# A change to a kernel

A Trainium2 kernel in raw Bass. Each change is traced through the code before it is run; then its result is given, and at the end why.

## The kernel

This version passes the check below. Parts that the changes do not touch are left out, as marked.

~~~python
import concourse.bass as bass
from concourse import mybir
from contextlib import ExitStack
def gnn_two_layer_kernel(nc: bass.Bass, A: dict, out: bass.AP, debug=False):
    F32 = mybir.dt.float32
    I32 = mybir.dt.int32
    BF16 = mybir.dt.bfloat16
    ALU = mybir.AluOpType
    ACT = mybir.ActivationFunctionType
    X_AXIS = mybir.AxisListType.X
    ds = bass.ds
    P = 128
    N, D = A["x"].shape
    E = A["src"].shape[0]
    H = A["edge_attr_8"].shape[1]
    DH = D // H
    NRBF = A["edge_attr_20"].shape[1]
    C = A["L1_gnn_W_in2f_s"].shape[0]
    FD = A["L0_gnn_W1"].shape[1]
    KT = D // P
    FT = FD // P
    NT = -(-N // P)
    NP = NT * P
    NH = NP // 2
    ROWS = [min(P, N - P * t) for t in range(NT)]
    TILE_PIECES = sum(1 + (r % 16 > 0) for r in ROWS)
# ... lines 27 to 46 stand in the diff
    LOG2 = 0.6931471805599453
    Y0 = (4.0 * 3.141592653589793) ** -0.5
    Y1 = (3.0 / (4.0 * 3.141592653589793)) ** 0.5
    RC = C ** -0.5
    R2F = (2 * C) ** -0.5
    NCOMP = 8
# ... lines 53 to 59 stand in the diff
            return ctx.enter_context(nc.sbuf_tensor(name, shape, dt))
        def dram(name, shape, dt=F32):
# ... lines 62 to 68 stand in the diff
            def carve(width, dt=F32, parts=P):
                words = width if dt != BF16 else width // 2
                a = tensor[0:parts, at[0]:at[0] + words]
                at[0] += words
                assert at[0] <= tensor.shape[1], (at[0], tensor.shape)
                return a if dt == F32 else a.bitcast(dt)
# ... lines 75 to 78 left out
        BIG = sb("BIG", [P, KT * NP + 2 * FT * D])
        HT, PART1, PART2 = BIG[:, 0:KT * NP], BIG[:, KT * NP:KT * NP + FT * D], BIG[:, KT * NP + FT * D:]
        ARENA = sb("ARENA", [P, FT * NP])
# ... lines 82 to 91 left out
        W1_PIECES, W2_PIECES = FD // D, 6
        carve = region(PART2[:, 0:PACK1_AT])
        raw0 = carve(2 * EC * H, parts=EP).rearrange("p (a c h) -> p a c h", a=2, h=H)
        raw_r = carve(EC * 3, parts=EP).rearrange("p (c i) -> p c i", i=3)
        rsq = carve(EC * 3, parts=EP).rearrange("p (c i) -> p c i", i=3)
        rnorm = carve(EC * 2, parts=EP).rearrange("p (a c) -> p a c", a=2)
# ... lines 98 to 124 stand in the diff
        xin, xin_t, xst = gelu_t[:, 0:4, :], gelu_t[:, 4:8, :], gelu_t[:, 8:12, :]
        assert C == P
        carve = region(HN)
        M = carve(2 * 2 * 9 * HF).rearrange("p (w u m f) -> p w u m f", w=2, u=2, m=9)
        carve = region(H0)
        xg = carve(4 * 2 * 4 * HF).rearrange("p (w u j f) -> p w u j f", w=4, u=2, j=4)
        hs = carve(2 * 2 * P).rearrange("p (w n) -> p w n", w=2)
        carve = region(PART2)
# ... lines 133 to 136 left out
        carve = region(ARENA)
        agg1 = carve(NT * NCOMP * C).rearrange("p (t m f) -> p t m f", t=NT, m=NCOMP)
        s_z = carve(NP)
        s_e = carve(NP)
# ... lines 141 to 169 stand in the diff
        ones = sb("ones", [P, P])
        tri = sb("tri", [P, P])
# ... lines 172 to 176 left out
        minus_pen = sb("minus_pen", [P, 1])
# ... lines 178 to 181 left out
        wf1 = sb("wf1", [NRBF, C])
        bf1 = sb("bf1", [C, 1])
        wf2 = sb("wf2", [P, 2, 4 * HF])
# ... lines 185 to 197 stand in the diff
            return PS[:, b:b + 2, :].rearrange("p b n -> p (b n)")
# ... lines 199 to 201 left out
        def pieces(rows):
            whole = rows - rows % 16
            return [(a, b) for a, b in ((0, whole), (whole, rows)) if a < b]
        sems = {}
        def S(name):
            if name not in sems:
                sems[name] = ctx.enter_context(nc.semaphore(name))
            return sems[name]
# ... lines 210 to 216 left out
        class LoopChain:
# ... lines 218 to 221 left out
            def __call__(self, ins):
                self.n += 1
                ins.then_inc(self.sem, 1)
                self.eng.wait_ge(self.sem, self.base + self.i * self.per + self.n)
            def mark(self, ins):
                self.n += 1
                ins.then_inc(self.sem, 1)
                return self.base + self.i * self.per + self.n
        def turns(eng, body, ring, n):
            def step(first, k, i):
# ... lines 232 to 244 stand in the diff
            return PS[:, 2 * j:2 * j + 2, 0:NH]
        def s_pair(u, j):
# ... lines 247 to 252 stand in the diff
        block = ctx.enter_context(nc.Block())
        @block.sync
        def _(sp):
            for j, name in enumerate(("dst", "src")):
                for a, b in pieces(EP):
                    sp.dma_start(keyi[a:b, j, :], A[name].rearrange("(p c) -> p c", p=EP)[a:b, :]).then_inc(S("ld_keys"), 16)
            for j, name in enumerate(("edge_attr_8", "edge_attr_8_n2")):
                for a, b in pieces(EP):
                    sp.dma_start(raw0[a:b, j, :, :],
                                 A[name].rearrange("(p c) h -> p c h", p=EP)[a:b, :, :]).then_inc(S("ld_bias"), 16)
            def fill(k):
# ... lines 264 to 299 left out
            sp.dma_start(WO[:, :, :], A["L0_gnn_Wo"].rearrange("(k p) n -> p k n", p=P)).then_inc(S("ld_wo"), 16)
            def reload(k):
                sp.wait_ge(S(f"scattered{k}"), 16 * EC)
                sp.dma_start(slots[k][:, :, :],
                             slots_dram[k][:, :].rearrange("(p c) w -> p c w", p=P)).then_inc(S(f"ld_slots{k}"), 16)
            reload(0)
            sp.wait_ge(S("st_v"), 16 * TILE_PIECES)
            for j, name in enumerate(("L0_gnn_bo", "L0_gnn_b2")):
                sp.dma_start(brow[:, j * D:(j + 1) * D], A[name].rearrange("(a n) -> a n", a=1).to_broadcast([P, D])
# ... lines 309 to 320 stand in the diff
                at = slice(f * W2_EARLY // W2_PIECES, (f + 1) * W2_EARLY // W2_PIECES)
                sp.dma_start(w2[:, at, :], w2_dram[:, at, :]).then_inc(S("ld_w2a"), 16)
            reload(1)
            sp.dma_start(w2[:, W2_EARLY:, :], w2_dram[:, W2_EARLY:, :]).then_inc(S("ld_w2b"), 16)
            for t in range(NT):
                sp.wait_ge(S("x_rows"), t + 1)
# ... lines 327 to 337 left out
        def _(pool):
# ... lines 339 to 341 left out
            pool.memset(slots0[:, :, 0:1], -1.0).then_inc(S("dummy"), 1)
            pool.memset(zer[:, :], 0.0).then_inc(S("consts"), 1)
            pool.memset(eps[:, :], EPS).then_inc(S("consts"), 1)
            pool.memset(ones[:, :], 1.0).then_inc(S("consts"), 1)
            link(pool.memset(ident[:, :], 0.0))
            pool.affine_select(out=ident[:, :], in_=ident[:, :], compare_op=ALU.not_equal, fill=1.0, base=0,
                               pattern=[[-1, P]], channel_multiplier=1).then_inc(S("consts"), 1)
            link(pool.memset(tri[:, :], 1.0))
            pool.affine_select(out=tri[:, :], in_=tri[:, :], compare_op=ALU.is_gt, fill=0.0, base=0,
# ... lines 351 to 358 stand in the diff
                for c in range(EC):
# ... lines 360 to 371 left out
            pool.affine_select(out=ident_b[:, :], in_=ident_b[:, :], compare_op=ALU.not_equal, fill=1.0, base=0,
                               pattern=[[-1, P]], channel_multiplier=1)
            for u in range(4):
# ... lines 375 to 386 stand in the diff
                pool.indirect_dma_start(out=logit[:, c, :], out_offset=None, in_=s_table[:, :],
                                        in_offset=bass.IndirectOffsetOnAxis(ap=gidx[:, 2, c:c + 1], axis=0)
                                        ).then_inc(S(f"s_in{k % 4}"), 16)
            pool.wait_ge(S("ld_b2rows"), 32)
# ... lines 391 to 397 stand in the diff
                                        in_offset=bass.IndirectOffsetOnAxis(ap=gidx[:, 0, c:c + 1], axis=0)
                                        ).then_inc(S(f"v_in{c % VR}"), 16)
            scatter_edges(1, W1)
            pool.wait_ge(S("slots_ready"), 2)
# ... lines 402 to 416 left out
        def _(act):
# ... lines 418 to 447 left out
            for n, b in enumerate(QK_ORDER):
                act.wait_ge(S("qk_mm"), n + 1)
                act.activation(qk_t[:, b, :].rearrange("p (a n) -> p a n", a=2),
# ... lines 451 to 479 stand in the diff
            for n, (what, t) in enumerate(WO_STEPS):
# ... lines 481 to 487 left out
                else:
                    for k in range(KT):
                        ins = act.activation(dst[:, k, :], block_t[:, k, :], ACT.Identity,
                                             scale=lnp[:, 2, k:k + 1], bias=lnp[:, 3, k:k + 1])
                ins.then_inc(S("tr_sb"), 1)
            for f in range(FT):
                act.wait_ge(S("w1_mm"), f + 1)
                act.activation(gelu_t[:, f, :].rearrange("p (a n) -> p a n", a=2),
                               PS[:, 4 + 2 * (f % 2):6 + 2 * (f % 2), 0:NH], ACT.Gelu,
                               bias=b1col[:, f:f + 1]).then_inc(S("gelu"), 1)
# ... lines 498 to 521 left out
            for half in range(2):
# ... lines 523 to 525 left out
                def filters_out(n, w):
                    act.wait_ge(S("w_mm"), n + base + 1)
                    act.wait_ge(S("m_done"), n + base + 1)
                    for u in range(2):
                        ins = act.activation(wcut[:, w, u, :, :].rearrange("p b f -> p (b f)"),
                                             PS[:, 5 + w, u * 4 * HF:(u + 1) * 4 * HF], ACT.Identity,
                                             scale=slots1[:, ds(n * 2 + u, 1), 2])
# ... lines 533 to 556 left out
            act.activation(s_e[:, :], s_t[:, :], ACT.Ln, bias=1.0).then_inc(S("s_ln"), 1)
        @block.vector
        def _(dve):
            link = Chain(dve, "dve_chain")
            for name in ("msg_done", "agg_mm", "m_done", "w_sb", "agg1_mm"):
                dve.sem_inc(S(name), 2)
            dve.wait_ge(S("consts"), 1)
            dve.wait_ge(S("ld_keys"), 32 * EDGE_PIECES)
# ... lines 565 to 576 stand in the diff
                dve.sem_inc(S("counts"), 1)
                if k == 0:
                    link(dve.tensor_copy(out=keyf[:, 1, :], in_=keyi[:, 1, :]))
# ... lines 580 to 617 stand in the diff
            dve.sem_inc(S("packed"), 1)
            dve.wait_ge(S("consts"), 7)
# ... lines 620 to 643 left out
            dve.wait_ge(S("ld_r"), 32 * EDGE_PIECES)
# ... lines 645 to 650 stand in the diff
            dve.wait_ge(S("rnorm_done"), 1)
# ... lines 652 to 655 left out
            dve.sem_inc(S("packed"), 1)
# ... lines 657 to 663 left out
            for t in range(NT):
                dve.wait_ge(S("v0_mm"), t + 1)
                if t >= 4:
                    dve.wait_ge(S("st_v"), 16 * 4)
# ... lines 668 to 679 stand in the diff
                dve.wait_ge(S(f"st_s{b}"), stored_s(max(range(b, SU, 3))))
# ... lines 681 to 699 stand in the diff
                lg = logit[:, 4 * k:4 * k + 4, :]
# ... lines 701 to 704 left out
                parts = [lg3[:, w, :, part * H:(part + 1) * H] for part in range(3)]
# ... lines 706 to 709 left out
                dve.tensor_copy(out=parts[2], in_=lg_rest).then_inc(S("split"), 1)
            def chunk_max(c):
                dve.wait_ge(S("mask_t"), c + 1)
# ... lines 713 to 746 stand in the diff
                    dve.wait_ge(S("agg_mm"), c + 3 - MR)
                dve.tensor_scalar(O[:, m, :], iota_n[:, :], local[:, 0, ds(c, 1)], None, ALU.is_equal
                                  ).then_inc(S("oh2_done"), 1)
                dve.wait_ge(S(f"v_in{v}"), i * 16 + 16)
                dve.tensor_tensor(out=msgs[:, m, :].rearrange("p (h d) -> p h d", h=H),
# ... lines 752 to 758 stand in the diff
                                          op0=ALU.is_equal, op1=ALU.add))
            link(dve.reciprocal(den[:, 0, :], den[:, 1, :]))
            for t in range(NT):
                dve.tensor_tensor(out=hn[:, t, :].rearrange("p (h d) -> p h d", h=H),
                                  in0=PS[:, t, :].rearrange("p (h d) -> p h d", h=H),
                                  in1=den[:, 0, t * H:(t + 1) * H].unsqueeze(2).to_broadcast([P, H, DH]),
                                  op=ALU.mult).then_inc(S("att_sb"), 1)
# ... lines 766 to 921 left out
            for t in range(NT):
# ... lines 923 to 928 left out
                dve.sem_inc(S("out_rows"), 1)
        @block.tensor
        def _(pe):
# ... lines 932 to 939 stand in the diff
                pe.wait_ge(S(ready), NT)
# ... lines 941 to 961 left out
            for u in range(SU):
                t, a = u // 2, u % 2
                for j in range(KT):
                    if u:
                        pe.wait_ge(S("s_sb") if j % 2 else S("s_sb_a"), 2 * (u - 1) + j // 2 + 1)
                    for z in range(2):
                        rows = slice(z * DH, (z + 1) * DH)
# ... lines 969 to 981 left out
            def transpose_quad(k):
                w = k % 2
# ... lines 984 to 1006 stand in the diff
            def load_tiles(c, n, key):
                _, tiles = nc.values_load_multi_w_load_instructions(
# ... lines 1009 to 1013 left out
            pe.wait_ge(S("edge_consts"), 1)
# ... lines 1015 to 1047 stand in the diff
                    load_tiles(c, VR, 0)
                tile = turn_tiles[v]
                pe.wait_ge(S("msg_done"), c + 3)
                pe.matmul(PS[:, ds(tile, 1), :].rearrange("p a n -> p (a n)"), O[:, m, :], msgs[:, m, :],
                          start=False, stop=False)
# ... lines 1053 to 1059 stand in the diff
                for k in range(KT):
# ... lines 1061 to 1141 left out
            pe.wait_ge(S("tiles"), 2)
# ... lines 1143 to 1219 left out
~~~

## The check

Each version is built for the chip and then run in the instruction-level simulator with its race detector on. The run must end, and the outputs must be finite and agree with the reference within bounds. A version can fail by a data race, a semaphore race, a deadlock, NaN or inf, wrong values, a read of memory that it has not written, or a refusal by the build. The simulator fills memory that was never written with NaN and refuses most reads of bytes that still belong to an earlier tile.

## Change 1, to the kernel above

~~~diff
--- before.py
+++ after.py
@@ -27,20 +27,25 @@
     EP = next(p for p in range(P, 0, -1) if E % p == 0)
     EC = E // EP
     EDGE_PIECES = 1 + (EP % 16 > 0)
-    CH = (E + NT * (P - 1)) // P
-    CH += -CH % 4
-    SLOTS = CH * P
+    TW = (P // 2, P)
+    NB = tuple(-(-N // w) for w in TW)
+    CHS = tuple((lambda n: n + -n % 4)((E + b * (P - 1)) // P) for b in NB)
+    CH0, CH = CHS
+    PAIRS = CH0 // 2
+    NBM = max(NB)
     W0 = 3 + H
     W1 = 6 + NRBF
     HF = C // 2
     G4 = 4
     GB = 3
-    QB = 21
+    QB = 15
+    MXB = -(-PAIRS // QB)
     QUADS = CH // 4
+    QUADS0 = CH0 // 4
     WARM = 20
     SU = 2 * NT
-    MR = 3
-    VR = 6
+    MR = 4
+    VR = 8
     ZB = CH // (G4 * GB)
     PENALTY = 1e30
     EPS = 1e-5
@@ -53,7 +58,7 @@
     COMP_SCALE = [Y0 * RC * R2F, Y1 * RC * R2F * 3 ** -0.5] + [Y0 * RC * R2F] * 3 + [Y1 * RC * R2F] * 3
     SL = 8
     SG = EC // SL
-    assert CH % VR == 0 and VR % MR == 0 and MR <= 4 and EC % (2 * SL) == 0 and CH % (G4 * GB) == 0 and CH % QB == 0 and CH % G4 == 0 and QB * 3 * H <= 512 and D == 4 * C
+    assert CH0 % VR == 0 and VR % MR == 0 and MR <= 4 and CH0 % 4 == 0 and CH % (G4 * GB) == 0 and CH % G4 == 0 and QB * 3 * H <= 512 and MXB <= 3 and D == 4 * C
     ctx = ExitStack()
     with ctx:
         def sb(name, shape, dt=F32):
@@ -62,7 +67,7 @@
             return nc.dram_tensor(name, shape, dt, kind="ExternalOutput" if debug else "Internal")
         s_table = dram("s_table", [N * N, H])
         v_table = dram("v_table", [N, D])
-        slots_dram = [dram("slots0_dram", [SLOTS, W0]), dram("slots1_dram", [SLOTS, W1])]
+        slots_dram = [dram("slots0_dram", [CH0 * P, W0]), dram("slots1_dram", [CH * P, W1])]
         x_table = [dram(f"x_table{h}", [N, 4 * HF]) for h in range(2)]
         def region(tensor):
             at = [0]
@@ -98,27 +103,27 @@
         pack = [carve(EC * W0, parts=EP).rearrange("p (c w) -> p c w", w=W0),
                 PART2[0:EP, PACK1_AT:].rearrange("p (c w) -> p c w", w=W1)]
         keyf = carve(2 * EC, parts=EP).rearrange("p (k c) -> p k c", k=2)
-        ge = carve((NT + 1) * EC, parts=EP).rearrange("p (t c) -> p t c", c=EC)
-        in_b = carve(NT * EC, parts=EP).rearrange("p (t c) -> p t c", c=EC)
-        cum = carve(NT * EC, parts=EP).rearrange("p (t c) -> p t c", c=EC)
+        ge = carve((NBM + 1) * EC, parts=EP).rearrange("p (t c) -> p t c", c=EC)
+        in_b = carve(NBM * EC, parts=EP).rearrange("p (t c) -> p t c", c=EC)
+        cum = carve(NBM * EC, parts=EP).rearrange("p (t c) -> p t c", c=EC)
         carve = region(PART2[:, 0:PACK1_AT])
-        OTb = carve(SLOTS, BF16)
+        OTb = carve(PAIRS * P, BF16)
         carve = region(ARENA)
         qk_t = carve(2 * KT * NP).rearrange("p (b n) -> p b n", b=2 * KT)
         s_buf = [carve(NH * H), carve(NH * H), HN[:, :]]
         vg = ARENA[:, 0:VR * D].rearrange("p (v n) -> p v n", v=VR)
         assert VR * D <= NT * D + 4 * D and NH * H == NT * D
         carve = region(ARENA[:, NT * D + 7 * D:NT * D + 10 * D])
-        one_hots = carve(2 * 4 * P, BF16).rearrange("p (w u n) -> p w u n", w=2, u=4)
-        pen = carve(2 * 4 * P, BF16).rearrange("p (w n) -> p w n", w=2)
+        one_hots = carve(2 * 2 * P, BF16).rearrange("p (w i n) -> p w i n", w=2, i=2)
+        pen = carve(2 * 2 * P, BF16).rearrange("p (w n) -> p w n", w=2)
         lg3 = carve(2 * 4 * 32, BF16).rearrange("p (w u k) -> p w u k", w=2, u=4)
         lg_t = carve(2 * P, BF16).rearrange("p (w n) -> p w n", w=2)
         lg_rest = carve(4 * H).rearrange("p (u h) -> p u h", u=4)
         msgs = ARENA[:, NT * D + 4 * D:NT * D + (4 + MR) * D].rearrange("p (m n) -> p m n", m=MR)
         v_st = PART1[:, KT * 3 * D:].rearrange("p (u n) -> p u n", u=4)
-        new_tile = ARENA[:, NT * D + 6 * D + 2 * H * P:][:, 0:2 * H * CH].rearrange("p (w n) -> p w n", w=2)
-        assert 2 * H * CH <= 4 * D
-        h_t = BIG[:, 0:SLOTS]
+        new_tile = ARENA[:, NT * D + 6 * D + 2 * H * P:][:, 0:2 * H * PAIRS].rearrange("p (w n) -> p w n", w=2)
+        assert 2 * H * PAIRS <= 4 * D
+        h_t = BIG[:, 0:CH * P]
         carve = region(HN)
         ft = carve(2 * G4 * P).rearrange("p (r n) -> p r n", r=2)
         zln = [carve(GB * G4 * P), H0[:, 0:GB * G4 * P]]
@@ -141,29 +146,39 @@
         s_t = carve(NP)
         v_t = carve(3 * NP).rearrange("p (i n) -> p i n", i=3)
         keyi = sb("keyi", [EP, 2, EC], I32)
-        zer = sb("zer", [P, CH])
-        small = sb("small", [P, 2, 4, NT])
-        small_i = sb("small_i", [P, 2, NT], I32)
-        start = sb("start", [P, 2, NT])
-        offs = sb("offs", [P, 2, NT])
+        zer = sb("zer", [P, CH0])
+        small = sb("small", [P, 2, 4, NBM])
+        small_i = sb("small_i", [P, 2, NBM], I32)
+        start = sb("start", [P, 2, NBM])
+        offs = sb("offs", [P, 2, NBM])
         pos = sb("pos", [EP, 2, EC], I32)
-        iota_c = sb("iota_c", [P, CH])
+        iota_c = sb("iota_c", [P, CH0])
+        iota_m = sb("iota_m", [P, CH0])
         iota_n = sb("iota_n", [P, P])
-        tilef = sb("tilef", [P, 2, CH])
-        tilei = sb("tilei", [P, 2, CH], I32)
-        slots0 = sb("slots0", [P, CH, W0])
+        tilef = sb("tilef", [P, 2, CH0])
+        tile_p = sb("tile_p", [P, CH0])
+        tilei = sb("tilei", [P, 2, CH0], I32)
+        slots0 = sb("slots0", [P, CH0, W0])
         slots1 = sb("slots1", [P, CH, W1])
         slots = [slots0, slots1]
-        local = sb("local", [P, 2, CH])
-        gidx = sb("gidx", [P, 3, CH], I32)
-        logit = sb("logit", [P, CH, H])
+        local = sb("local", [P, 2, CH0])
+        local_w = sb("local_w", [P, CH0])
+        gidx = sb("gidx", [P, 3, CH0], I32)
+        logit = sb("logit", [P, CH0, H])
         head_of = sb("head_of", [P, H], BF16)
-        pick = sb("pick", [P, H, P], BF16)
+        pick = sb("pick", [P, 2, H, P], BF16)
+        half_of = sb("half_of", [P, 2, 2], BF16)
+        head_half = sb("head_half", [P, 2, 2, H], BF16)
+        swap = sb("swap", [P, P])
+        apart = sb("apart", [P, 1])
         iota_b = sb("iota_b", [P, P], BF16)
         qk_bias = sb("qk_bias", [P, 2 * KT])
-        cmax = sb("cmax", [P, H, CH])
-        mc = sb("mc", [P, H, CH])
-        mc3 = sb("mc3", [P, CH, 3, H], BF16)
+        cmax_all = sb("cmax_all", [P, 4 * C])
+        cmax = cmax_all[:, 0:H * PAIRS].rearrange("p (h c) -> p h c", h=H)
+        mc_all = sb("mc_all", [P, 4 * C])
+        mc = mc_all[:, 0:H * PAIRS].rearrange("p (h c) -> p h c", h=H)
+        assert H * PAIRS <= 4 * C
+        mc3 = sb("mc3", [P, PAIRS, 3, H], BF16)
         O = sb("O", [P, 4, P])
         ident_b = sb("ident_b", [P, P], BF16)
         ident = sb("ident", [P, P])
@@ -185,13 +200,13 @@
         BROWS = 65
         bf2 = sb("bf2", [BROWS, 2, 4 * HF], BF16)
         ones_b = sb("ones_b", [BROWS, P], BF16)
-        wfr = mc[:, :, :].rearrange("p h c -> p (h c)")[:, 0:4 * C]
+        wfr = mc_all[:, :]
         zero_w = sb("zero_w", [P, 512], BF16)
         win = sb("win", [P, 2, C])
         w1sv = sb("w1sv", [P, 2, 2, C])
         w2sv = sb("w2sv", [P, 2, C])
-        bfraw = cmax[0:1, :, :].rearrange("p h c -> p (h c)")[:, 0:4 * C]
-        bf2_part = cmax[0:1, :, :].rearrange("p h c -> p (h c)").bitcast(BF16)[:, 0:4 * C]
+        bfraw = cmax_all[0:1, :]
+        bf2_part = cmax_all[0:1, :].bitcast(BF16)[:, 0:4 * C]
         bf2_rest = brow[0:1, 2 * D:2 * D + 4 * C]
         PS = ctx.enter_context(nc.psum_tensor("PS", [P, 8, 512], F32))
         def pair(b):
@@ -232,13 +247,13 @@
                 body(first + k, k % ring, i + k // ring)
             for k in range(n):
                 step(0, k, 0)
-            with eng.Fori(1, CH // n - 1) as j:
+            with eng.Fori(1, CH0 // n - 1) as j:
                 for k in range(n):
                     step(j * n, k, j * (n // ring))
             for k in range(n):
-                step(CH - n, k, (CH - n) // ring)
+                step(CH0 - n, k, (CH0 - n) // ring)
         def within(c, back=0, ahead=0):
-            return not isinstance(c, int) or (c - back >= 0 and c + ahead < CH)
+            return not isinstance(c, int) or (c - back >= 0 and c + ahead < CH0)
         QK_ORDER = [b for j in range(KT) for b in (j, KT + j)]
         QK_BANKS = (4, 6, 2)
         def s_psum(u, j):
@@ -247,6 +262,14 @@
             return s_buf[u % 3].rearrange("p (n h) -> p h n", h=H)[:, 2 * j:2 * j + 2, :]
         def stored_s(u):
             return 16 * sum(1 + (ROWS[w // 2] % 16 > 0) for w in range(u % 3, u + 1, 3))
+        def half_col(i, z):
+            return half_of[:, i, z:z + 1]
+        def mx_rows(n):
+            b, z = n // 2, n % 2
+            p0, p1 = QB * b, min(QB * (b + 1), PAIRS)
+            return logit[:, 2 * p0 + z:2 * p1:2, :]
+        def mx_banks(n):
+            return (6, 7, 4, 5, 2, 3)[n]
         WO_STEPS = [("att", 0), ("att", 1), ("att", 2), ("norm", 0), ("att", 3), ("norm", 1), ("att", 4),
                     ("norm", 2), ("norm", 3), ("norm", 4)]
         assert NT == 5
@@ -309,12 +332,12 @@
                              ).then_inc(S("ld_b2rows"), 16)
             for n in range(KT * W1_PIECES):
                 k, at = n // W1_PIECES, slice(n % W1_PIECES * D, (n % W1_PIECES + 1) * D)
-                sp.wait_ge(S("max_done"), (n + 1) * CH // (KT * W1_PIECES + 1))
+                sp.wait_ge(S("max_done"), (n + 1) * PAIRS // (KT * W1_PIECES + 1))
                 sp.dma_start(w1[:, k, at], A["L0_gnn_W1"][k * P:(k + 1) * P, at]).then_inc(S("ld_w1"), 16)
-            sp.wait_ge(S("exp_done"), CH // QB)
+            sp.wait_ge(S("exp_done"), 2 * MXB)
             sp.dma_start(wfr, A["L1_gnn_Wf2"][:, 0:4 * C]).then_inc(S("ld_wf2"), 16)
             sp.dma_start(bfraw, A["L1_gnn_bf2"][0:4 * C].rearrange("(a n) -> a n", a=1)).then_inc(S("ld_wf2"), 16)
-            sp.wait_ge(S("mx_mm"), CH)
+            sp.wait_ge(S("mx_mm"), PAIRS)
             w2_dram = A["L0_gnn_W2"].rearrange("(f p) n -> p f n", p=P)
             for f in range(W2_PIECES):
                 sp.wait_ge(S("w1_mm"), f + 1)
@@ -351,8 +374,12 @@
                                pattern=[[1, P]], channel_multiplier=-1).then_inc(S("consts"), 1)
             pool.iota(iota_n[:, :], pattern=[[1, P]], base=0, channel_multiplier=0,
                       allow_small_or_imprecise_dtypes=True).then_inc(S("consts"), 1)
-            pool.iota(iota_c[:, :], pattern=[[1, CH]], base=0, channel_multiplier=0,
-                      allow_small_or_imprecise_dtypes=True).then_inc(S("consts"), 1)
+            pool.iota(iota_c[:, :], pattern=[[1, CH0]], base=0, channel_multiplier=0,
+                      allow_small_or_imprecise_dtypes=True)
+            for z in range(2):
+                ins = pool.iota(iota_m[:, z:CH0:2], pattern=[[1 - 2 * z, PAIRS]], base=z * (CH0 - 1), channel_multiplier=0,
+                                allow_small_or_imprecise_dtypes=True)
+            ins.then_inc(S("consts"), 1)
             def scatter_edges(k, w):
                 pool.wait_ge(S("packed"), k + 1)
                 pool.wait_ge(S(f"filled{k}"), 16)
@@ -375,12 +402,21 @@
                 for part in range(3):
                     link(pool.affine_select(out=head_of[:, :], in_=head_of[:, :], compare_op=ALU.not_equal, fill=1.0,
                                             base=-32 * u - H * part, pattern=[[-1, H]], channel_multiplier=1))
+            link(pool.memset(half_of[:, :, :], 0.0))
+            for i in range(2):
+                for z in range(2):
+                    a = 64 * i + 32 * z
+                    link(pool.memset(half_of[a:a + 32, i, z:z + 1], 1.0))
+            link(pool.memset(swap[:, :], 0.0))
+            for d in (P // 2, -P // 2):
+                link(pool.affine_select(out=swap[:, :], in_=swap[:, :], compare_op=ALU.not_equal, fill=1.0, base=d,
+                                        pattern=[[-1, P]], channel_multiplier=1))
             pool.sem_inc(S("edge_consts"), 1)
             scatter_edges(0, W0)
-            pool.wait_ge(S("slots_ready"), 1)
+            pool.wait_ge(S("pairs_ready"), 1)
             for b in range(3):
                 pool.wait_ge(S(f"st_s{b}"), stored_s(max(range(b, SU, 3))))
-            for c in range(CH):
+            for c in range(CH0):
                 k = c // 4
                 if c % 4 == 0 and k >= 4:
                     pool.wait_ge(S(f"s_in{k % 4}"), 64 * (k // 4))
@@ -391,7 +427,8 @@
             pool.tensor_tensor(out=h0, in0=h0, in1=brow[:, 0:D].unsqueeze(1).to_broadcast([P, NT, D]), op=ALU.add
                                ).then_inc(S("res_bo"), 1)
             pool.wait_ge(S("st_v"), 16 * TILE_PIECES)
-            for c in range(CH):
+            pool.wait_ge(S("slots_ready"), 1)
+            for c in range(CH0):
                 if c >= VR:
                     pool.wait_ge(S("msg_done"), c - VR + 3)
                 pool.indirect_dma_start(out=vg[:, c % VR, :], out_offset=None, in_=v_table[:, :],
@@ -451,29 +488,32 @@
                                PS[:, QK_BANKS[n % 3]:QK_BANKS[n % 3] + 2, 0:NH], ACT.Identity, bias=qk_bias[:, b:b + 1],
                                scale=float(D) ** -0.5 if b < KT else 1.0).then_inc(S("qk_sb"), 1)
             act.wait_ge(S("edge_consts"), 1)
-            act.activation(pick[:, :, :], head_of[:, :].unsqueeze(2).to_broadcast([P, H, P]), ACT.Copy
-                           ).then_inc(S("pick_done"), 1)
+            act.wait_ge(S("head_half"), 1)
+            for i in range(2):
+                for z in range(2):
+                    ins = act.activation(pick[:, i, :, z * P // 2:(z + 1) * P // 2],
+                                         head_half[:, i, z, :].unsqueeze(2).to_broadcast([P, H, P // 2]), ACT.Copy)
+            ins.then_inc(S("pick_done"), 1)
             for u in range(SU):
                 if u >= 3:
                     act.wait_ge(S(f"st_s{u % 3}"), stored_s(u - 3))
                 for j in range(0, KT, 2):
                     act.wait_ge(S("s_mm"), KT * u + j + 1)
                     act.activation(s_pair(u, j), s_psum(u, j), ACT.Copy).then_inc(S("s_sb_a"), 1)
-            for k in range(QUADS):
+            for k in range(QUADS0):
                 w = k % 2
                 act.wait_ge(S("ot_ps"), k + 1)
-                act.activation(OTb[:, 4 * k * P:4 * (k + 1) * P], PS[:, 4 + w, :], ACT.Copy).then_inc(S("ot_b"), 1)
+                act.activation(OTb[:, 2 * k * P:2 * (k + 1) * P], PS[:, 4 + w, 0:2 * P], ACT.Copy).then_inc(S("ot_b"), 1)
                 if k >= 2:
-                    act.wait_ge(S("mask_t"), 4 * (k - 1))
-                act.activation(pen[:, w, :], PS[:, 4 + w, :], ACT.Identity, bias=minus_pen[:, :], scale=PENALTY
+                    act.wait_ge(S("mask_t"), 2 * (k - 1))
+                act.activation(pen[:, w, :], PS[:, 4 + w, 0:2 * P], ACT.Identity, bias=minus_pen[:, :], scale=PENALTY
                                ).then_inc(S("pen_done"), 1)
                 act.wait_ge(S("lgt_ps"), k + 1)
                 act.activation(lg_t[:, w, :], PS[:, 6 + w, 0:P], ACT.Copy).then_inc(S("lgt_sb"), 1)
             link(act.activation(std[:, 0:1], eps[:, :], ACT.Exp))
-            for b in range(CH // QB):
-                act.wait_ge(S("shifted"), b + 1)
-                act.activation(logit[:, QB * b:QB * (b + 1), :], logit[:, QB * b:QB * (b + 1), :], ACT.Exp
-                               ).then_inc(S("exp_done"), 1)
+            for n in range(2 * MXB):
+                act.wait_ge(S("shifted"), n + 1)
+                act.activation(mx_rows(n), mx_rows(n), ACT.Exp).then_inc(S("exp_done"), 1)
             def sqrt_tile(k, t):
                 act.wait_ge(S(f"ln{k}_stats"), t + 1)
                 act.activation(std[:, t:t + 1], mv[:, t, 1:2], ACT.Sqrt, bias=eps[:, :]).then_inc(S(f"ln{k}_std"), 1)
@@ -565,12 +605,13 @@
             def bucket(k):
                 link(dve.tensor_copy(out=keyf[:, k, :], in_=keyi[:, k, :]))
                 dve.memset(ge[:, 0, :], 1.0)
-                link(dve.memset(ge[:, NT, :], 0.0))
-                for t in range(1, NT):
-                    ins = dve.tensor_scalar(ge[:, t, :], keyf[:, k, :], float(P * t), None, ALU.is_ge)
+                nb = NB[k]
+                link(dve.memset(ge[:, nb, :], 0.0))
+                for t in range(1, nb):
+                    ins = dve.tensor_scalar(ge[:, t, :], keyf[:, k, :], float(TW[k] * t), None, ALU.is_ge)
                 link(ins)
-                link(dve.tensor_tensor(out=in_b, in0=ge[:, 0:NT, :], in1=ge[:, 1:NT + 1, :], op=ALU.subtract))
-                for t in range(NT):
+                link(dve.tensor_tensor(out=in_b[:, 0:nb, :], in0=ge[:, 0:nb, :], in1=ge[:, 1:nb + 1, :], op=ALU.subtract))
+                for t in range(nb):
                     ins = dve.tensor_tensor_scan(out=cum[:, t, :], data0=in_b[:, t, :], data1=zer[0:EP, 0:EC],
                                                  initial=0.0, op0=ALU.add, op1=ALU.add)
                 link(ins)
@@ -580,38 +621,50 @@
                     link(dve.scalar_tensor_tensor(out=pack[0].bitcast(I32)[:, :, 2], in0=keyf[:, 0, :], scalar=float(N),
                                                   in1=keyf[:, 1, :], op0=ALU.mult, op1=ALU.add))
                 dve.wait_ge(S("prefix"), k + 1)
-                link(dve.tensor_copy(out=small[:, k, 0:2, :], in_=PS[:, 0, 0:2 * NT].rearrange("p (a t) -> p a t", a=2)))
+                link(dve.tensor_copy(out=small[:, k, 0:2, 0:nb], in_=PS[:, 0, 0:2 * nb].rearrange("p (a t) -> p a t", a=2)))
                 dve.sem_inc(S("prefix_sb"), 1)
-                link(dve.tensor_scalar(small[:, k, 2, :], small[:, k, 1, :], float(P - 1), None, ALU.add))
-                link(dve.tensor_copy(out=small_i[:, k, :], in_=small[:, k, 2, :]))
-                link(dve.tensor_scalar(small_i[:, k, :], small_i[:, k, :], 7, None, ALU.arith_shift_right))
-                link(dve.tensor_copy(out=small[:, k, 3, :], in_=small_i[:, k, :]))
+                link(dve.tensor_scalar(small[:, k, 2, 0:nb], small[:, k, 1, 0:nb], float(P - 1), None, ALU.add))
+                link(dve.tensor_copy(out=small_i[:, k, 0:nb], in_=small[:, k, 2, 0:nb]))
+                link(dve.tensor_scalar(small_i[:, k, 0:nb], small_i[:, k, 0:nb], 7, None, ALU.arith_shift_right))
+                link(dve.tensor_copy(out=small[:, k, 3, 0:nb], in_=small_i[:, k, 0:nb]))
                 link(dve.memset(start[:, k, 0:1], 0.0))
-                link(dve.tensor_tensor_scan(out=start[:, k, 1:NT], data0=small[:, k, 3, 0:NT - 1],
-                                            data1=zer[:, 0:NT - 1], initial=0.0, op0=ALU.add, op1=ALU.add))
-                link(dve.scalar_tensor_tensor(out=offs[:, k, :], in0=start[:, k, :], scalar=float(P),
-                                              in1=small[:, k, 0, :], op0=ALU.mult, op1=ALU.add))
-                link(dve.tensor_scalar(offs[:, k, :], offs[:, k, :], -1.0, None, ALU.add))
-                for t in range(NT):
+                link(dve.tensor_tensor_scan(out=start[:, k, 1:nb], data0=small[:, k, 3, 0:nb - 1],
+                                            data1=zer[:, 0:nb - 1], initial=0.0, op0=ALU.add, op1=ALU.add))
+                link(dve.scalar_tensor_tensor(out=offs[:, k, 0:nb], in0=start[:, k, 0:nb], scalar=float(P),
+                                              in1=small[:, k, 0, 0:nb], op0=ALU.mult, op1=ALU.add))
+                link(dve.tensor_scalar(offs[:, k, 0:nb], offs[:, k, 0:nb], -1.0, None, ALU.add))
+                for t in range(nb):
                     ins = dve.scalar_tensor_tensor(out=ge[:, t, :], in0=cum[:, t, :], scalar=offs[0:EP, k, t:t + 1],
                                                    in1=in_b[:, t, :], op0=ALU.add, op1=ALU.mult)
                 link(ins)
-                link(dve.tensor_reduce(out=cum[:, 0, :], in_=ge[:, 0:NT, :].rearrange("p t c -> p c t"),
+                link(dve.tensor_reduce(out=cum[:, 0, :], in_=ge[:, 0:nb, :].rearrange("p t c -> p c t"),
                                        axis=X_AXIS, op=ALU.add))
                 link(dve.tensor_copy(out=pos[:, k, :], in_=cum[:, 0, :]))
                 link(dve.tensor_scalar(pos[:, k, :], pos[:, k, :], 7, None, ALU.arith_shift_right))
                 link(dve.tensor_copy(out=cum[:, 1, :], in_=pos[:, k, :]))
-                link(dve.tensor_scalar(cum[:, 1, :], cum[:, 1, :], float(1 - P * CH), None, ALU.mult))
-                link(dve.scalar_tensor_tensor(out=pos[:, k, :], in0=cum[:, 0, :], scalar=float(CH), in1=cum[:, 1, :],
+                at, col = cum[:, 1, :], cum[:, 1, :]
+                link(dve.scalar_tensor_tensor(out=cum[:, 0, :], in0=at, scalar=float(-P), in1=cum[:, 0, :],
+                                              op0=ALU.mult, op1=ALU.add))
+                if k == 0:
+                    col = cum[:, 2, :]
+                    link(dve.tensor_scalar(col, at, -2.0, float(2 * CH0 - 1), ALU.mult, ALU.add))
+                    link(dve.scalar_tensor_tensor(out=col, in0=at, scalar=2.0, in1=col, op0=ALU.mult, op1=ALU.min))
+                link(dve.scalar_tensor_tensor(out=pos[:, k, :], in0=cum[:, 0, :], scalar=float(CHS[k]), in1=col,
                                               op0=ALU.mult, op1=ALU.add))
                 dve.tensor_copy(out=pack[k][:, :, 0], in_=keyf[:, k, :])
                 link(dve.tensor_copy(out=pack[k].bitcast(I32)[:, :, 1], in_=keyi[:, 1 - k, :]))
             def chunk_tiles(k):
-                link(dve.tensor_scalar(tilef[:, k, :], iota_c[:, :], start[:, k, 1:2], None, ALU.is_ge))
-                for t in range(2, NT):
-                    link(dve.scalar_tensor_tensor(out=tilef[:, k, :], in0=iota_c[:, :], scalar=start[:, k, t:t + 1],
+                chunk = iota_c if k else iota_m
+                link(dve.tensor_scalar(tilef[:, k, :], chunk[:, :], start[:, k, 1:2], None, ALU.is_ge))
+                for t in range(2, NB[k]):
+                    link(dve.scalar_tensor_tensor(out=tilef[:, k, :], in0=chunk[:, :], scalar=start[:, k, t:t + 1],
                                                   in1=tilef[:, k, :], op0=ALU.is_ge, op1=ALU.add))
-                dve.tensor_copy(out=tilei[:, k, :], in_=tilef[:, k, :]).then_inc(S("tiles"), 1)
+                if k == 0:
+                    link(dve.tensor_copy(out=tilei[:, 0, :], in_=tilef[:, 0, :]))
+                    link(dve.tensor_scalar(tilei[:, 0, :], tilei[:, 0, :], 1, None, ALU.arith_shift_right))
+                    dve.tensor_copy(out=tile_p[:, :], in_=tilei[:, 0, :]).then_inc(S("tiles"), 1)
+                else:
+                    dve.tensor_copy(out=tilei[:, k, :], in_=tilef[:, k, :]).then_inc(S("tiles"), 1)
             bucket(0)
             dve.wait_ge(S("ld_bias"), 32 * EDGE_PIECES)
             link(dve.tensor_tensor(out=pack[0][:, :, 3:W0], in0=raw0[:, 0, :, :], in1=raw0[:, 1, :, :], op=ALU.add))
@@ -645,6 +698,11 @@
             link(dve.tensor_tensor(out=rsq, in0=raw_r, in1=raw_r, op=ALU.mult))
             link(dve.tensor_reduce(out=rnorm[:, 0, :], in_=rsq, axis=X_AXIS, op=ALU.add))
             dve.sem_inc(S("rsq_done"), 1)
+            dve.wait_ge(S("edge_consts"), 1)
+            for i in range(2):
+                for z in range(2):
+                    ins = dve.tensor_scalar(head_half[:, i, z, :], head_of[:, :], half_col(i, z), None, ALU.mult)
+            ins.then_inc(S("head_half"), 1)
             bucket(1)
             chunk_tiles(1)
             dve.wait_ge(S("ld_f"), 16 * EDGE_PIECES)
@@ -668,12 +726,16 @@
                 dve.tensor_tensor(out=v_st[:, t % 4, :], in0=PS[:, 2 * (t % 4), :], in1=brow[:, 2 * D:], op=ALU.add
                                   ).then_inc(S("v_rows"), 1)
             def slot_data(k):
+                n = CHS[k]
                 dve.wait_ge(S(f"ld_slots{k}"), 16)
-                link(dve.scalar_tensor_tensor(out=local[:, k, :], in0=tilef[:, k, :], scalar=float(-P),
-                                              in1=slots[k][:, :, 0], op0=ALU.mult, op1=ALU.add))
-                link(dve.tensor_copy(out=gidx[:, k, :], in_=slots[k][:, :, :].bitcast(I32)[:, :, 1]))
                 if k == 0:
                     link(dve.tensor_copy(out=gidx[:, 2, :], in_=slots[0][:, :, :].bitcast(I32)[:, :, 2]))
+                    dve.sem_inc(S("pairs_ready"), 1)
+                    link(dve.scalar_tensor_tensor(out=local_w[:, :], in0=tilef[:, 0, :], scalar=float(-TW[0]),
+                                                  in1=slots[0][:, :, 0], op0=ALU.mult, op1=ALU.add))
+                link(dve.scalar_tensor_tensor(out=local[:, k, 0:n], in0=tilef[:, k, 0:n] if k else tile_p[:, :],
+                                              scalar=float(-P), in1=slots[k][:, :, 0], op0=ALU.mult, op1=ALU.add))
+                link(dve.tensor_copy(out=gidx[:, k, 0:n], in_=slots[k][:, :, :].bitcast(I32)[:, :, 1]))
                 dve.sem_inc(S("slots_ready"), 1)
             slot_data(0)
             for b in range(3):
@@ -681,19 +743,26 @@
             link(dve.memset(lg3, 0.0))
             edge = new_tile.rearrange("p w (h c) -> p w h c", h=H)
             link(dve.memset(new_tile, 1.0))
-            for w in range(2):
-                link(dve.tensor_tensor(out=edge[:, w, :, 1 - w:CH - w],
-                                       in0=tilef[:, 0, 1:CH].unsqueeze(1).to_broadcast([P, H, CH - 1]),
-                                       in1=tilef[:, 0, 0:CH - 1].unsqueeze(1).to_broadcast([P, H, CH - 1]),
-                                       op=ALU.not_equal))
+            for z in range(2):
+                rows = slice(z * P // 2, (z + 1) * P // 2)
+                first = tilef[rows, 0, z:CH0:2]
+                for w in range(2):
+                    link(dve.tensor_tensor(out=edge[rows, w, :, 1 - w:PAIRS - w],
+                                           in0=first[:, 1:PAIRS].unsqueeze(1).to_broadcast([P // 2, H, PAIRS - 1]),
+                                           in1=first[:, 0:PAIRS - 1].unsqueeze(1).to_broadcast([P // 2, H, PAIRS - 1]),
+                                           op=ALU.not_equal))
             dve.tensor_scalar(new_tile, new_tile, -PENALTY, None, ALU.mult)
+            link(dve.tensor_tensor(out=apart[:, :], in0=tilef[:, 0, CH0 - 2:CH0 - 1], in1=tilef[:, 0, CH0 - 1:CH0],
+                                   op=ALU.not_equal))
+            link(dve.tensor_scalar(apart[:, :], apart[:, :], -PENALTY, None, ALU.mult))
             def onehots(k):
                 w = k % 2
                 if k >= 2:
                     dve.wait_ge(S("ot_ps"), k - 1)
                 for u in range(4):
-                    ins = dve.tensor_scalar(one_hots[:, w, u, :], iota_b[:, :], local[:, 0, 4 * k + u:4 * k + u + 1], None,
-                                            ALU.is_equal)
+                    c = 4 * k + u
+                    ins = dve.tensor_scalar(one_hots[:, w, u // 2, u % 2 * P // 2:(u % 2 + 1) * P // 2], iota_b[:, 0:P // 2],
+                                            local_w[:, c:c + 1], None, ALU.is_equal)
                 ins.then_inc(S("oh_done"), 1)
             def logits(k):
                 w = k % 2
@@ -713,34 +782,40 @@
                 dve.tensor_reduce(out=cmax[:, :, c], in_=pair(2 * (c % 2)).rearrange("p (h n) -> p h n", h=H),
                                   axis=X_AXIS, op=ALU.max).then_inc(S("max_done"), 1)
             onehots(0)
-            for k in range(QUADS + 1):
-                if k < QUADS:
-                    if k + 1 < QUADS:
+            for k in range(QUADS0 + 1):
+                if k < QUADS0:
+                    if k + 1 < QUADS0:
                         onehots(k + 1)
                     logits(k)
                 if k:
-                    for u in range(4):
-                        chunk_max(4 * k - 4 + u)
-            dve.wait_ge(S("max_done"), CH)
-            running, whole = mc[:, :, :].rearrange("p h c -> p (h c)"), cmax[:, :, :].rearrange("p h c -> p (h c)")
+                    for i in range(2):
+                        chunk_max(2 * k - 2 + i)
+            dve.wait_ge(S("max_done"), PAIRS)
+            running, whole = mc_all[:, 0:H * PAIRS], cmax_all[:, 0:H * PAIRS]
             link(dve.tensor_tensor_scan(out=running, data0=new_tile[:, 0, :], data1=whole,
                                         initial=0.0, op0=ALU.add, op1=ALU.max))
+            dve.sem_inc(S("half_max"), 1)
+            dve.wait_ge(S("swapped"), 1)
+            link(dve.scalar_tensor_tensor(out=mc[:, :, PAIRS - 1], in0=PS[:, 4, 0:H], scalar=apart[:, :],
+                                          in1=mc[:, :, PAIRS - 1], op0=ALU.add, op1=ALU.max))
             link(dve.tensor_tensor_scan(out=whole[:, ::-1], data0=new_tile[:, 1, ::-1], data1=running[:, ::-1],
                                         initial=0.0, op0=ALU.add, op1=ALU.max))
-            whole = cmax[:, :, :].rearrange("p h c -> p c h")
+            whole = cmax.rearrange("p h c -> p c h")
             for part in range(3):
                 link(dve.tensor_copy(out=mc3[:, :, part, :], in_=whole))
                 if part < 2:
                     link(dve.tensor_tensor(out=whole, in0=whole, in1=mc3[:, :, part, :], op=ALU.subtract))
             dve.sem_inc(S("mc_done"), 1)
-            for b in range(CH // QB):
-                dve.wait_ge(S("mx_mm"), QB * (b + 1))
+            for n in range(2 * MXB):
+                b, z = n // 2, n % 2
+                width = min(QB, PAIRS - QB * b)
+                dve.wait_ge(S("mx_mm"), QB * b + width)
+                mx = PS[:, mx_banks(n), 0:width * 3 * H].rearrange("p (c a h) -> p c a h", a=3, h=H)
+                lg = mx_rows(n)
                 for part in range(3):
-                    lg = logit[:, QB * b:QB * (b + 1), :]
-                    mx = PS[:, 6 + b % 2, 0:QB * 3 * H].rearrange("p (c a h) -> p c a h", a=3, h=H)[:, :, part, :]
-                    link(dve.tensor_tensor(out=lg, in0=lg, in1=mx, op=ALU.subtract))
+                    link(dve.tensor_tensor(out=lg, in0=lg, in1=mx[:, :, part, :], op=ALU.subtract))
                 dve.sem_inc(S("shifted"), 1)
-            dve.wait_ge(S("exp_done"), CH // QB)
+            dve.wait_ge(S("exp_done"), 2 * MXB)
             def second_pass(c, v, i):
                 m = v % MR
                 if within(c, back=MR):
@@ -752,7 +827,7 @@
                                   in0=vg[:, v, :].rearrange("p (h d) -> p h d", h=H),
                                   in1=logit[:, ds(c, 1), :].rearrange("p a h -> p (a h)").unsqueeze(2).to_broadcast([P, H, DH]),
                                   op=ALU.mult).then_inc(S("msg_done"), 1)
-            turns(dve, second_pass, VR, 12)
+            turns(dve, second_pass, VR, VR)
             dve.wait_ge(S("agg_closed"), 1)
             link(dve.tensor_copy(out=den[:, 0, :], in_=PS[:, 5, 0:NT * H]))
             link(dve.scalar_tensor_tensor(out=den[:, 1, :], in0=den[:, 0, :], scalar=0.0, in1=den[:, 0, :],
@@ -932,8 +1007,9 @@
             pe.wait_ge(S("consts"), 7)
             def bucket_sums(k):
                 pe.wait_ge(S("counts"), k + 1)
-                pe.matmul(PS[:, 0, 0:NT], tri[0:EP, :], cum[:, :, EC - 1], start=True, stop=True)
-                pe.matmul(PS[:, 0, NT:2 * NT], ones[0:EP, :], cum[:, :, EC - 1], start=True, stop=True
+                nb = NB[k]
+                pe.matmul(PS[:, 0, 0:nb], tri[0:EP, :], cum[:, 0:nb, EC - 1], start=True, stop=True)
+                pe.matmul(PS[:, 0, nb:2 * nb], ones[0:EP, :], cum[:, 0:nb, EC - 1], start=True, stop=True
                           ).then_inc(S("prefix"), 1)
             bucket_sums(0)
             def transposes(groups, ready, done, freed, src, banks):
@@ -984,23 +1060,23 @@
                 pe.wait_ge(S("oh_done"), k + 1)
                 if k >= 2:
                     pe.wait_ge(S("pen_done"), k - 1)
-                for u in range(4):
-                    ins = pe.matmul(PS[:, 4 + w, u * P:(u + 1) * P], one_hots[:, w, u, :], ident_b[:, :], start=True, stop=True)
+                for i in range(2):
+                    ins = pe.matmul(PS[:, 4 + w, i * P:(i + 1) * P], one_hots[:, w, i, :], ident_b[:, :], start=True, stop=True)
                 ins.then_inc(S("ot_ps"), 1)
                 pe.wait_ge(S("split"), k + 1)
                 if k >= 2:
                     pe.wait_ge(S("lgt_sb"), k - 1)
                 pe.matmul(PS[:, 6 + w, 0:P], lg3[:, w, :, :].rearrange("p u k -> p (u k)"), ident_b[:, :], start=True, stop=True
                           ).then_inc(S("lgt_ps"), 1)
-            def spread(c, u, w):
-                rows = slice(32 * u, 32 * u + 3 * H)
-                if c >= 2:
-                    pe.wait_ge(S("max_done"), c - 1)
+            def spread(p, i, w):
+                rows = slice(64 * i, 64 * i + 64)
+                if p >= 2:
+                    pe.wait_ge(S("max_done"), p - 1)
                 for b in range(2):
-                    pe.matmul(PS[:, 2 * (c % 2) + b, :], ident_b[:, :],
-                              pen[:, w, u * P:(u + 1) * P].unsqueeze(1).to_broadcast([P, H // 2, P]), start=True, stop=False)
+                    pe.matmul(PS[:, 2 * (p % 2) + b, :], ident_b[:, :],
+                              pen[:, w, i * P:(i + 1) * P].unsqueeze(1).to_broadcast([P, H // 2, P]), start=True, stop=False)
                     for h in range(H // 2):
-                        ins = pe.matmul(PS[:, 2 * (c % 2) + b, h * P:(h + 1) * P], pick[rows, b * H // 2 + h, :],
+                        ins = pe.matmul(PS[:, 2 * (p % 2) + b, h * P:(h + 1) * P], pick[rows, i, b * H // 2 + h, :],
                                         lg_t[rows, w, :], start=False, stop=(h == H // 2 - 1))
                 ins.then_inc(S("mask_t"), 1)
             turn_tiles = []
@@ -1015,33 +1091,38 @@
             pe.wait_ge(S("pick_done"), 1)
             pe.wait_ge(S("slots_ready"), 1)
             for n in range(WARM):
-                pe.matmul(PS[:, n % 2, :], ident_b[:, :], pick[:, 0:4, :].rearrange("p h n -> p (h n)"), start=True, stop=True)
+                pe.matmul(PS[:, n % 2, :], ident_b[:, :], pick[:, 0, 0:4, :].rearrange("p h n -> p (h n)"), start=True, stop=True)
             transpose_quad(0)
-            for k in range(QUADS):
-                if k + 1 < QUADS:
+            for k in range(QUADS0):
+                if k + 1 < QUADS0:
                     transpose_quad(k + 1)
                 pe.wait_ge(S("pen_done"), k + 1)
                 pe.wait_ge(S("lgt_sb"), k + 1)
-                for u in range(4):
-                    spread(4 * k + u, u, k % 2)
+                for i in range(2):
+                    spread(2 * k + i, i, k % 2)
             zeros_l, zeros_r = zero_w[:, 0:P], zero_w[:, :]
             def open_close(banks, start):
                 for b in banks:
                     ins = pe.matmul(PS[:, b, :], zeros_l, zeros_r, start=start, stop=not start)
                 return ins
-            pe.wait_ge(S("max_done"), CH)
-            pe.wait_ge(S("pen_done"), QUADS)
+            pe.wait_ge(S("max_done"), PAIRS)
+            pe.wait_ge(S("pen_done"), QUADS0)
             pe.wait_ge(S("tiles"), 1)
-            open_close(range(6), True)
-            pe.wait_ge(S("ot_b"), QUADS)
+            open_close((0, 1), True)
+            pe.wait_ge(S("half_max"), 1)
+            pe.matmul(PS[:, 4, 0:H], swap[:, :], mc[:, :, PAIRS - 1], start=True, stop=True).then_inc(S("swapped"), 1)
+            pe.wait_ge(S("ot_b"), QUADS0)
             pe.wait_ge(S("mc_done"), 1)
-            for c in range(CH):
-                b = c // QB
-                if b >= 2:
-                    pe.wait_ge(S("shifted"), b - 1)
-                pe.matmul(PS[:, 6 + b % 2, c % QB * 3 * H:(c % QB + 1) * 3 * H], OTb[:, c * P:(c + 1) * P],
-                          mc3[:, c, :, :].rearrange("p a h -> p (a h)"),
-                          start=True, stop=True).then_inc(S("mx_mm"), 1)
+            for p in range(PAIRS):
+                n = p // QB * 2
+                at = slice(p % QB * 3 * H, (p % QB + 1) * 3 * H)
+                for z in range(2):
+                    rows = slice(z * P // 2, (z + 1) * P // 2)
+                    ins = pe.matmul(PS[:, mx_banks(n + z), at], OTb[rows, p * P:(p + 1) * P],
+                                    mc3[rows, p, :, :].rearrange("p a h -> p (a h)"), start=True, stop=True)
+                ins.then_inc(S("mx_mm"), 1)
+            pe.wait_ge(S("shifted"), 2 * MXB)
+            open_close(range(2, 6), True)
             def second_pass(c, v, i):
                 m = v % MR
                 if v == 0:
@@ -1053,7 +1134,7 @@
                 pe.matmul(PS[:, 5, ds(tile * H, H)], O[:, m, :],
                           logit[:, ds(c, 1), :].rearrange("p a h -> p (a h)"),
                           start=False, stop=False).then_inc(S("agg_mm"), 1)
-            turns(pe, second_pass, VR, 12)
+            turns(pe, second_pass, VR, VR)
             open_close(range(6), False).then_inc(S("agg_closed"), 1)
             def output_projection(t):
                 pe.wait_ge(S("tr_sb"), WO_STEPS.index(("att", t)) + 1)
~~~

### Trace

**Step 1. Hunks in order.**
- Constants: 64-wide windows for k=0, `CH0`, `PAIRS`, `NB`, `QB=15`, `MXB`, `MR=4`, `VR=8`.
- `slots_dram[0]` is resized. `ge`, `in_b`, `cum` take `NBM` rows. `OTb`, `one_hots`, `pen`, `new_tile` are halved.
- SBUF: new `iota_m`, `tile_p`, `local_w`, `half_of`, `head_half`, `swap`, `apart`; `pick` doubles; `cmax_all` and `mc_all` back `cmax`, `mc`, `wfr`, `bfraw`.
- `turns`, `within`, `mx_rows`, `mx_banks` (6,7,4,5,2,3).
- SP waits use `PAIRS` and `2 * MXB`.
- Pool: iotas, `half_of`, `swap`, `pairs_ready`, a later `slots_ready` wait.
- ACT: `pick` from `head_half`, two-pair quads, six exps.
- DVE: bucket, tiles, head masks, edges, one-hots, half-max merge, shifts.
- PE: pair spreads, swap matmul, split mx matmuls, later opening of banks 2 to 5.

**Step 2. Sizes.** `NH * H == NT * D`, NT=5 and D=4·128=512 give 320·H=2560, so H=8. The old asserts make CH a multiple of 84 and at most 128, so CH=84 and E lies in 9733..10244. `EC % 16 == 0` permits E=10000 (EP=125, EC=80) or E=10240 among others. For 10000 and ten windows, 11270//128=88, so CH0=88, and 88%8=0. For 10240, 89 rounds to 92 and the assert would refuse. E is not printed. The split handling of rows not divisible by 16 fits 125. The rest uses CH0=88, PAIRS=44, MXB=3; 15·24=360 fits 512, and 8·44=352 fits 512.

**Step 3. Does the enlarged scratch fit?** raw0 1280, raw_r 240, rsq 240, rnorm 160, pack0 880, keyf 160, ge 880, in_b 800, cum 800: 5440 words. The rearrange of `PART2[0:EP, PACK1_AT:]`, with the EC-wide copy from `keyf` into `pack[k][:, :, 0]`, forces PACK1_AT = FT·512 − EC·W1. With FT=16 and NRBF=20 that is 8192−2080=6112. FT and NRBF are not printed, but the fit is comfortable for those values. New and grown named tensors add about 4.3 KiB and the smaller maxima return about 3.1 KiB, a net growth near 1.2 KiB; the total cannot be formed.

**Step 4. ARENA overlap.** `msgs` now spans words 4608..6656. `one_hots` is 6144..6400 and `pen` 6400..6656, so m=3 lands on both. Are they dead? PE's last read of `pen` raises `mask_t`, and `chunk_max` waits on it. Its `one_hots` read precedes that on PE. DVE writes `msgs` only after these and after `exp_done`, so the overlap is harmless. `vg` is 0..4096 over `qk_t` 0..5120. Pool has waited for every `st_s` store, which follows every score matmul. `new_tile` is 7680..8384, over `s_buf[1]`, behind DVE's `st_s` waits.

**Step 5. Slot mapping.** `col = min(2*at, 175 - 2*at)`. at=0 gives 0, at=43 gives 86, at=44 gives 87, at=87 gives 1. `iota_m` holds p at column 2p and 87−p at column 2p+1: column 87 holds 44, column 1 holds 87. They agree. pos=(cum−128·at)·88+col, maximum 11263, exact in fp32 and inside 88·128 rows. For k=1 the formula reduces to the old one. `col` uses `cum[:, 2, :]`, dead once `ge` has been built; PE's read of `cum` ended before `prefix`.

**Step 6. Constants and counts.** The two iotas without an increment precede the counted one, so `consts` still reaches the same total. The Trainium skill's "GPSIMD Engine Reference" warns that consecutive Pool instructions are no barrier between cores; these iotas do not read each other, and each core runs its own share in order before the last one completes. `half_of` and `swap` writes are linked and precede `edge_consts`. Window counts start at 0; `arith_shift_right` by 1 gives tiles 0..4, and `tile_p` then raises `tiles`.

**Step 7. Could the new head_half wait deadlock?** ACT waits `head_half`; DVE raises it before `bucket(1)` after waiting `edge_consts`. Printed Pool code raises that before `scatter_edges(0)`. DVE needs nothing from ACT's `pick` there. Part of Pool's preamble is left out. No cycle is printed. `half_col` is a bf16 [P,1] scalar; "DVE Perf Modes" in the Trainium skill allows a scalar read at its own dtype.

**Step 8. Quads.** k=0: chunks 0..3 go to `one_hots[:, 0, 0/1, 0:64 or 64:128]`, and the transposes give rows z·64+node. Unused slots have dst −1, so `local_w` is negative and matches nothing. `pick` selects rows 32(2i+z)+8·part+h, inside rows 64i..64i+64, correct for chunk 2i+z. Padding rows of `lg3` are zeroed. Does anything stall? PE k=1 needs `split` 3, reached after `chunk_max(0)` and `(1)`, which need `mask_t` 2, raised at PE k=0. `spread(2)` needs `max_done` 1. The last, k=21, spreads pairs 42 and 43. ACT at k=2 waits `mask_t` 2, the spreads of quad 0. The pipeline advances.

**Step 9. Maxima.** Edge w=0 fills 1..43 and keeps a reset at 0; w=1 fills 0..42 and keeps one at 43. z=1 walks chunks 87 down to 44. A window crossing the middle meets at pair 43. `swap` exchanges halves; `apart` is 0 when windows match and −1e30 otherwise. PE waits `half_max`, DVE waits `swapped`. The merge has one PSUM tensor input. Empty nodes stay finite near −1e30 and are multiplied by 0. The reverse scan then spreads the merged value.

**Step 10. Is there a PSUM conflict around mx?** Pairs 0..14 use banks 6/7, 15..29 use 4/5, 30..43 use 2/3. Banks 6/7 were released by all `lgt_sb`; 4/5 by `pen_done` 22 and `mc_done`, the latter after DVE read the swap result; 2/3 by `max_done` 44. The Trainium skill's "PSUM — Partial Sum Buffer" forbids different row tiles in one bank at once; z=0 and z=1 go to different banks here. DVE waits `mx_mm` 15, 30, 44 before reading. Opening banks 2 to 5 waits `shifted` 6. Banks 0/1 are opened after all maxima and not used by mx. Every reuse has a wait.

**Step 11. Shift and exp.** n=4, z=0 covers columns 60,62..86: 14, matching width 14; z=1 covers 61..87. ACT's exp on even columns may overlap DVE on odd columns. Their bytes are disjoint, 32-byte rows apart. The reload of `mc_all` and `cmax_all` waits `exp_done` 6, after every DVE use.

**Step 12. Second pass.** Turn ranges are 0..7, Fori j=1..9, then 80..87 with i=10. `v_in` wait is 16i+16. DVE c=4 waits `agg_mm` 3, which is base 2 plus chunk 0; O has four slots. Pool c=8 waits `msg_done` 3. PE loads eight tiles at v=0; 80+8=88 stays inside. The body of `load_tiles` is partly left out. Pool's v gathers now wait `slots_ready` 1 directly, and the score gathers wait `pairs_ready`, after `gidx[:, 2]`.

**Step 13. Layer two.** `slots1`, `local[:, 1, 0:84]`, `gidx[:, 1, 0:84]` and CH loops still hold 84; the tails 84..87 stay unwritten. Its reading lines are mostly left out.

**Step 14. Weighing.** No fault follows from the printed lines. The riskiest new access is the reuse of bank 4 for swap, mx and then accumulation; `mc_done` and the wait on `shifted` 2·MXB close it. What remains is unseen: the exact E, PACK1_AT and hidden uses of changed names. The version is expected to pass.

Verdict before the run: it passes the check (chance of passing: 79 in 100).

### Result

The version passed the check.

## Why change 1 passed

A near version failed with a data race:

~~~text
RaceCondition: Single-core race (core 0)
READ(gidx) without proper synchronization with prior op WRITE(gidx) which is DVE instruction #178, but this READ is only synchronized with DVE instructions through #175.
Prior Instruction I-2988 : DVE TensorCopy wait:S[dve_chain]>=98 out=[dt.int32@gidx_set:[[264, 128], [1, 88]]] in=[dt.int32@slots0_set+1:[[968, 128], [11, 88]]]  update:S[dve_chain]++1
[cut]
~~~

From that version to this one:

~~~diff
--- before.py
+++ after.py
@@ -428,4 +428,5 @@
                                ).then_inc(S("res_bo"), 1)
             pool.wait_ge(S("st_v"), 16 * TILE_PIECES)
+            pool.wait_ge(S("slots_ready"), 1)
             for c in range(CH0):
                 if c >= VR:
~~~

The easiest place to break is the split of one signal into two. In the passing kernel Pool waited on `slots_ready` before the score gathers, so the later value gathers were covered too. The change moves those gathers to `pairs_ready`, which DVE raises after `gidx[:, 2, :]` alone. The value gathers read `gidx[:, 0, c:c + 1]`, written later in `slot_data(0)`, after `local_w` and `local`. The added `pool.wait_ge(S("slots_ready"), 1)` covers that write.

The near version differs by that line only. Its message names a `gidx` read ordered through DVE #175 but not #178, a TensorCopy from `slots0_set+1` with 88 columns: the copy into row 0 of `gidx`, since the output `gidx_set` has no offset and column 1 of `slots[0]` holds the source index. The instruction that #175 stands for is likely the copy into `gidx[:, 2, :]`; two instructions, `local_w` and `local`, fit between. The reader's instruction is cut from the message; it is likely a value gather.

The other waits do not cover it. `st_v` counts stores of V rows, which DVE produces before `slot_data(0)`, and `msg_done` guards only `c >= VR`, so the first eight gathers have no such wait. The rule, an ordering wait between a writer and a reader on another engine, is the message's and the code's. The near version on a chip: not run.

The trace in hindsight. The forecast was right. Step 12 holds the deciding point: value gathers "wait `slots_ready` 1 directly" and score gathers wait `pairs_ready`, "after `gidx[:, 2]`". Step 14 ranked bank 4 as the riskiest access, and did not weigh this wait.

Step 1 is false where it says "`OTb`, `one_hots`, `pen`, `new_tile` are halved": `OTb` and `new_tile` scale with 84 to 44, and half of 84 is 42. It is also inexact where it gives `ge` `NBM` rows: the diff gives it `NBM + 1`, which step 3 counts rightly as 880 words. Other numbers recount correctly, among them 5440 words, 11263 and 8384.

The message's 88 columns and strides 264 and 968 confirm CH0=88 for the near version, which step 2 had assumed from E. The pass settles the fit of step 3 and, in the simulator, the hidden readers of step 13; both rested on left-out lines, as did part of step 7's preamble.

To carry over. When a change lets a reader start on an earlier signal than before, check each later read on that engine that the old wait also covered, and find a wait for the write it needs.
